# A change to a kernel

A Trainium2 kernel in raw Bass. Each change is traced through the code before it is run; then its result is given, and at the end why.

## The kernel

This version passes the check below. Parts that the changes do not touch are left out, as marked.

~~~python
from contextlib import ExitStack
import numpy as np
import concourse.bass as bass
from concourse import mybir
ALU = mybir.AluOpType
ACT = mybir.ActivationFunctionType
AX = mybir.AxisListType.X
F32 = mybir.dt.float32
BF16 = mybir.dt.bfloat16
F16 = mybir.dt.float16
I32 = mybir.dt.int32
U32 = mybir.dt.uint32
P = 128
N = 12500
E = 200000
D = 64
H = 4
HS = D // H
NT = 4
ET = 8
ED = 16
T = -(-N // P)
# ... lines 23 to 26 left out
J = -(-E // (P * C)) * C
NC = J // C
EP = P * J
# ... lines 30 to 34 left out
GRP = 14
assert T % GRP == 0
GROUPS = T // GRP
LNG = 8
LNGS = -(-T // LNG)
HOT = GROUPS * P
# ... lines 41 to 47 left out
BIG = 1e30
# ... lines 49 to 52 left out
G1 = 2 * D + 2
# ... lines 54 to 57 left out
BATCHES = -(-QUADS // BATCH)
ARENA = 25600
def wait(eng, sem, value):
    if isinstance(value, int) and value <= 0:
        return
    eng.wait_ge(sem, value)
    if not isinstance(value, int) and eng is CARRIER.get("sync"):
        eng.sem_inc(CARRIER["passed"], 1)
CARRIER = {}
def loop(eng, count, body):
    body(0)
    with eng.Fori(1, count) as i:
        body(i)
# ... lines 71 to 73 left out
def sl(i, scale, offset, size):
    start = i * scale + offset
    return slice(start, start + size) if isinstance(start, int) else bass.ds(start, size)
# ... lines 77 to 86 left out
    g.X = sb("X", [P, T, D])
    g.H = sb("Hn", [P, T, D])
    g.keep = sb("keep", [P, J])
# ... lines 90 to 92 left out
    g.spread = sb("spread", [P, J])
    g.first = sb("first", [P, 1], I32)
    g.first_s = sb("first_s", [P, 1], I32)
    g.fix = sb("fix", [P, 1], I32)
    g.start_i = sb("start_i", [P, T], I32)
    g.end_i = sb("end_i", [P, T], I32)
    g.deg = sb("deg", [P, T])
    g.onehot_type = sb("types", [P, T, NT])
    g.ident = sb("ident", [P, P])
# ... lines 102 to 109 left out
    g.W1 = sb("W1", [P, 132])
    g.w2row = sb("w2row", [P, D])
    g.a2row = sb("a2row", [P, D])
# ... lines 113 to 116 left out
    g.small = sb("small", [P, 8, T])
# ... lines 118 to 126 left out
    g.s_tab = dram("s_tab", [NP, 1])
    g.s_start = dram("s_start", [EP + NP, 1])
    g.tab0 = dram("tab0", [NP * ET, 2 * D])
    g.tab1 = dram("tab1", [NP, G1])
    g.tab3 = dram("tab3", [NP, D])
    g.rows0 = dram("rows0", [EP + P + 1, R0])
# ... lines 133 to 136 left out
def new_sem(nc, ctx, name):
    handle = ctx.enter_context(nc.semaphore(name))
    LAYER.append(handle)
    return handle
def pool_sem(g, name):
    return g.new_pool_sem(name)
# ... lines 143 to 145 left out
        def _(sp):
            for handle in LAYER:
                sp.sem_clear(handle)
    LAYER.clear()
LAYER = []
def view(g, at, *shape, dt=F32):
    n = int(np.prod(shape))
    if dt in (BF16, F16):
        ap = g.arena[:, at:at + -(-n // 2)].bitcast(dt)[:, 0:n]
        end = at + -(-n // 2)
    else:
        ap = g.arena[:, at:at + n]
        end = at + n
        if dt != F32:
            ap = ap.bitcast(dt)
    assert end <= ARENA, end
    if len(shape) == 2:
        ap = ap.rearrange("p (a b) -> p a b", b=shape[1])
    if len(shape) == 3:
        ap = ap.rearrange("p (a b c) -> p a b c", b=shape[1], c=shape[2])
    return ap, end
def halves(g):
    at = ARENA - J
    hi, at = view(g, at, J, dt=BF16)
    lo, at = view(g, at, J, dt=BF16)
# ... lines 171 to 173 left out
def load_phase(nc, ctx, g, a):
    sem = lambda n: new_sem(nc, ctx, "ld_" + n)
    s_pad, s_load, s_const, s_v, s_idx, s_zero = map(sem, ("pad", "load", "const", "v", "idx", "zero"))
    s_pe = sem("pe")
    at = 0
    dst, at = view(g, at, J, dt=I32)
    prev, at = view(g, at, J, dt=I32)
    et, at = view(g, at, J, dt=I32)
    src, idx8 = g.src[:, :], g.spread[:, :].bitcast(I32)
    zeros, at = view(g, at, J)
    ty, at = view(g, at, P, dt=I32)
    tyf, at = view(g, at, P)
    low, at = view(g, at, J, dt=I32)
    hi, lo = halves(g)
    att, at = view(g, at, ET, D)
    attT, at = view(g, at, ET, D)
    pri, at = view(g, at, ET)
    waT, at = view(g, at, 2 * D)
    iota_i, at = view(g, at, P, dt=I32)
    vecs, at = view(g, at, 8)
    a2cols, at = view(g, at, P)
    wraw, at = view(g, at, 2, D)
    nin = [0]
    with nc.psum_tensor("ld_att", [P, ET, D], F32) as ps_att, \
            nc.psum_tensor("ld_b", [P, ET, D], F32) as ps_b, \
            nc.psum_tensor("ld_w", [P, 512], F32) as ps_w, nc.Block() as block:
# ... lines 200 to 249 left out
        def _(act):
            act.wait_ge(s_pad, 1)
            n_zero = [0]
            def zero(out, in_):
                act.dma_start(out, in_).then_inc(s_zero, 16)
                n_zero[0] += 1
            zero(g.s_start[0:EP, :].rearrange("(p j) a -> p (j a)", p=P), zeros[:, 0:J])
            for rows, width in ((g.rows0, R0), (g.rows1, R1), (g.rows3, R3), (g.rows3b, D)):
                zero(rows[EP:EP + P, :], zeros[:, 0:width])
                zero(rows[EP + P:EP + P + 1, :], zeros[0:1, 0:width])
            act.wait_ge(s_zero, 16 * n_zero[0])
        @block.gpsimd
        def _(pool):
            pool.memset(g.ident[:, :], 0.0).then_inc(s_const, 1)
            pool.iota(iota_i, pattern=[[1, P]], base=0, channel_multiplier=0).then_inc(s_const, 1)
            pool.wait_ge(s_const, 2)
            pool.affine_select(out=g.ident[:, :], in_=g.ident[:, :], compare_op=ALU.not_equal, fill=1.0,
                               base=0, pattern=[[-1, P]], channel_multiplier=1).then_inc(s_const, 1)
# ... lines 268 to 367 left out
NORM_OPS = 8
def norm_buffers(g, at):
    xs, at = view(g, at, GRP, D)
    mean, at = view(g, at, GRP)
    var, at = view(g, at, GRP)
# ... lines 373 to 376 left out
    cols, full = sl(i, GRP, 0, GRP), [P, GRP, D]
# ... lines 378 to 398 left out
def scatter_starts(pool, g, rows, value, s_scat):
    for t in range(T):
        pool.indirect_dma_start(out=rows, out_offset=bass.IndirectOffsetOnAxis(ap=g.start_i[:, t:t + 1].bitcast(U32), axis=0),
                                in_=value(t), in_offset=None).then_inc(s_scat, 16)
def gather_ends(pool, g, rows, out, s_end, s_landed):
    def landed(step):
        pool.wait_ge(s_end[step % 2], 16 * GRP * (step // 2 + 1))
        pool.sem_inc(s_landed, 1)
    for step in range(T // GRP):
        for t in range(step * GRP, step * GRP + GRP):
            pool.indirect_dma_start(out=out(t), out_offset=None, in_=rows,
                                    in_offset=bass.IndirectOffsetOnAxis(ap=g.end_i[:, t:t + 1].bitcast(U32), axis=0))\
                .then_inc(s_end[step % 2], 16)
        if step:
            landed(step - 1)
    landed(T // GRP - 1)
def attention_nodes_phase(nc, ctx, g):
    sem = lambda n: new_sem(nc, ctx, "an_" + n)
    s_v, s_root, s_hm, s_tr, s_ht, s_kv, s_kvc, s_q, s_tab, s_tca, s_qdone, s_zero, s_blank = map(sem, (
        "v", "root", "masked", "turned", "turned_copied", "kv", "kv_copied", "q_copied", "tab", "tab_copied",
        "q_stored", "zeroed", "blank"))
    s_hot, s_cnt, s_pe, s_const, s_start, s_look, s_d = map(sem, (
        "hot", "cnt", "pe", "const", "starts", "ends_stored", "d"))
    s_lkd = pool_sem(g, "looked")
    s_scat = pool_sem(g, "scattered")
# ... lines 424 to 427 left out
    at = 0
    q, at = view(g, at, T, D)
    hm, at = view(g, at, GROUP, NT * D)
    ht, kv, tb = ([None] * 2 for _ in range(3))
    for b in range(2):
        ht[b], at = view(g, at, 2 * P)
        kv[b], at = view(g, at, P)
        tb[b], at = view(g, at, 2 * 512)
    zeros, at = view(g, at, C * D // 2)
    sq, _ = view(g, at, T, D)
# ... lines 438 to 444 left out
    tri, at = view(g, at, P)
    ones, at = view(g, at, P)
    node, at = view(g, at, T)
    node_i, at = view(g, at, T, dt=I32)
    part_i, at = view(g, at, 1, dt=I32)
    part, at = view(g, at, 1)
    look, at = view(g, at, 1, dt=I32)
    f, at = view(g, at, 8)
    assert at <= ARENA - J
    incl, tot, offs, start, has = (g.small[:, k, :] for k in range(3, 8))
    tab = g.tab0.rearrange("(t p e) c -> t p (e c)", p=P, e=ET)
    q_rows = g.q_start[0:EP, :].rearrange("(p c j) f -> p c (j f)", p=P, c=2 * NC)
    with ExitStack() as inner:
        bank = lambda n: inner.enter_context(nc.psum_tensor("an_" + n, [P, 512], F32))
        ps_c = bank("count")
        ps_t = bank("turn")
        ps_k = [bank(f"kv{b}") for b in range(2)]
        ps_b = [[bank(f"tab{b}{k}") for k in range(2)] for b in range(2)]
        block = inner.enter_context(nc.Block())
# ... lines 464 to 474 left out
            def body(i, n):
                wait(dve, s_tr, i * GROUP)
                v.tensor_tensor(hm[:, 0:n, :].rearrange("p a (k f) -> p a k f", k=NT),
                                g.H[:, sl(i, GROUP, 0, n), :].unsqueeze(2).to_broadcast([P, n, NT, D]),
                                g.onehot_type[:, sl(i, GROUP, 0, n), :].unsqueeze(3).to_broadcast([P, n, NT, D]),
                                ALU.mult).then_inc(s_hm, 1)
                for b in range(2):
                    wait(dve, s_cnt, i * 2 + (b - 1))
                    cols = sl(i, 2 * C, b * C, C)
                    v.tensor_tensor(hot_lo[b], g.iota_b[:, :].unsqueeze(1).to_broadcast([P, C, P]),
                                    lo[:, cols].unsqueeze(2).to_broadcast([P, C, P]), ALU.is_equal)
                    v.tensor_tensor(hot_hi[b], g.iota_b[:, 0:T].unsqueeze(1).to_broadcast([P, C, T]),
                                    hi[:, cols].unsqueeze(2).to_broadcast([P, C, T]), ALU.is_equal)\
                     .then_inc(s_hot, 1)
# ... lines 489 to 552 left out
            def body(i, n):
                for x in range(-2, n):
                    if x + 2 < n:
                        copy_turned(i, x + 2)
                    if 0 <= x + 1 < n:
                        copy_kv(i, x + 1)
                    if x >= 0:
                        copy_tab(i, x)
# ... lines 561 to 563 left out
            def turn(i, x):
                if x == 0:
                    pe.wait_ge(s_hm, i + 1)
                wait(pe, s_ht, i * GROUP + x)
                for k in range(2):
                    ins = nc.tensor.transpose(ps_t[:, k * P:k * P + P], hm[:, x, 2 * k * D:2 * k * D + 2 * D],
                                              g.ident[:, :])
                ins.then_inc(s_tr, 1)
# ... lines 572 to 615 left out
            def body(i, n):
                for k in range(4):
                    sp.dma_start(q_rows[:, sl(i, 4, k, 1), :].rearrange("p a n -> p (a n)"), zeros).then_inc(s_zero, 16)
                for x in range(n):
                    wait(sp, s_tca, i * GROUP + (x + 1))
                    sp.dma_start(tab[sl(i, GROUP, x, 1), :, :].rearrange("a p n -> (a p) n"), tb[x % 2])\
                      .then_inc(s_st[x % 2], 16)
# ... lines 623 to 664 left out
    for to, of in copies:
        ins = nc.scalar.copy(to, of)
    ins.then_inc(s_flags, 1)
def attention_edges_phase(nc, ctx, g):
    sem = lambda n: new_sem(nc, ctx, "ae_" + n)
    s_init, s_qe, s_prod, s_score, s_max, s_diff, s_args, s_exp, s_wtd, s_rows = map(sem, (
        "init", "q_spread", "products", "scores", "maxima", "diffs", "exp_args", "exps", "weighted",
        "rows"))
    s_qin, s_st = ([sem(n + str(b)) for b in range(2)] for n in ("q_in", "stored"))
    s_gath = [pool_sem(g, f"gathered{b}") for b in range(2)]
    s_first = pool_sem(g, "first")
    s_flags, s_den = sem("flags"), sem("weights")
    at = 0
# ... lines 678 to 682 left out
    a_, at = view(g, at, C, H)
    args_flat, at = view(g, at, 2 * C * H)
    args = args_flat.rearrange("p (a b h) -> p a b h", a=2, h=H)
    wts, at = view(g, at, C, H)
    q_rows = g.q_start[0:EP, :].rearrange("(p j) f -> p j f", p=P)
    with nc.psum_tensor("ae_keep", [P, J], F32) as keep, \
            nc.psum_tensor("ae_exps", [P, 2, C, H], F32) as exps, nc.Block() as block:
        decay, prob = exps[:, 0], exps[:, 1]
        @block.gpsimd
        def _(pool):
            pool.indirect_dma_start(out=qin[1][:, C - 1, :], out_offset=None, in_=g.q_tab,
                                    in_offset=bass.IndirectOffsetOnAxis(ap=g.first[:, 0:1].bitcast(U32), axis=0))\
                .then_inc(s_first, 16)
            gather_columns(pool, g.tab0, g.spread, kvr, s_gath, s_rows)
        @block.sync
        def _(sp):
            def body(i):
                for b in range(2):
                    wait(sp, s_qe, i * 2 + b)
                    wait(sp, s_prod, i * 2 + (b - 1))
                    sp.dma_start(qin[b], q_rows[:, sl(i, 2 * C, b * C, C), :]).then_inc(s_qin[b], 16)
            unroll(PAIRS, body)
            for b in range(2):
                wait(sp, s_st[b], 16 * PAIRS)
        @block.scalar
        def _(act):
            to_psum(nc, act, [(keep[:, :], g.keep[:, :])], s_flags)
            def body(i):
                for b in range(2):
                    act.wait_ge(s_args, i * 2 + (b + 1))
                    nc.scalar.activation(exps[:, :, :, :], args, ACT.Exp).then_inc(s_exp, 1)
                    nc.scalar.activation(wts, args[:, 1], ACT.Exp).then_inc(s_den, 1)
                    store_rows(act, i, b, g.rows0, R0, out, s_rows, s_st)
            unroll(PAIRS, body)
# ... lines 717 to 773 left out
def carry_phase(nc, ctx, g, tag, rows, width, last, soft, peak=None):
    sem = lambda n: new_sem(nc, ctx, tag + "_" + n)
    s_v, s_pe, s_a, s_put = map(sem, ("v", "pe", "a", "put"))
    s_row = pool_sem(g, "fixed_rows")
    at = ARENA - 13 * (P + 2)
    bufs = []
    for _ in range(11):
        x, at = view(g, at, P + 1)
        bufs.append(x)
    rep, carry_m, carry_s, decay, own, own_s, back_m, back_s, top, row_rep, peak_carry = bufs
    row, _ = view(g, ARENA - 13 * (P + 2) - 140, width)
    with nc.psum_tensor(tag + "_t", [P, 512], F32) as ps, nc.psum_tensor(tag + "_b", [P, 512], F32) as pb, \
            nc.Block() as block:
        first, count = soft[0:2]
        group2 = peak if soft and peak else None
        @block.gpsimd
        def _(pool):
            fix = bass.IndirectOffsetOnAxis(ap=g.fix[:, 0:1].bitcast(U32), axis=0)
            pool.indirect_dma_start(out=row, out_offset=None, in_=rows, in_offset=fix)\
                .then_inc(s_row, 16)
            pool.wait_ge(s_put, 1)
            pool.indirect_dma_start(out=rows, out_offset=fix, in_=row, in_offset=None).then_inc(s_row, 16)
            pool.wait_ge(s_row, 32)
# ... lines 797 to 805 left out
        def _(pe):
            nc.tensor.transpose(ps[0:count, 0:P], last[:, 0:count], g.ident[:, :])
            pe.wait_ge(s_v, 2)
            nc.tensor.transpose(ps[0:count, P:2 * P], rep[:, 0:count], g.ident[:, :])
            if group2:
                k0, k = group2
                nc.tensor.transpose(ps[0:k, 2 * P:3 * P], last[:, k0:k0 + k], g.ident[:, :]).then_inc(s_pe, 1)
            else:
                nc.tensor.transpose(ps[0:count, 2 * P:3 * P], last[:, 0:count], g.ident[:, :]).then_inc(s_pe, 1)
            pe.wait_ge(s_v, 9)
            nc.tensor.transpose(pb[:, 0:count], carry_m[0:count, 0:P], g.ident[0:count, 0:count])
            ins = nc.tensor.transpose(pb[:, P:P + count], carry_s[0:count, 0:P], g.ident[0:count, 0:count])
            if group2:
                ins = nc.tensor.transpose(pb[:, 2 * P:2 * P + k], peak_carry[0:k, 0:P], g.ident[0:k, 0:k])
            ins.then_inc(s_pe, 1)
        @block.scalar
        def _(act):
            act.wait_ge(s_v, 6)
            nc.scalar.activation(decay[0:count, 0:P], decay[0:count, 0:P], ACT.Exp)
            nc.scalar.activation(own[0:count, 0:P], own[0:count, 0:P], ACT.Exp).then_inc(s_a, 1)
            act.wait_ge(s_v, 12)
            nc.scalar.activation(back_m[:, 0:count], back_m[:, 0:count], ACT.Exp)
            nc.scalar.activation(row_rep[:, 0:count], row_rep[:, 0:count], ACT.Exp).then_inc(s_a, 1)
        @block.vector
        def _(dve):
# ... lines 831 to 836 left out
            v.tensor_tensor_scan(out=carry_m[0:count, 1:P + 1], data0=g.penT[0:count, :],
                                 data1=ps[0:count, P:2 * P], initial=-BIG, op0=ALU.add, op1=ALU.max)\
             .then_inc(s_v, 1)
            if group2:
                k = group2[1]
                v.tensor_tensor_scan(out=peak_carry[0:k, 1:P + 1], data0=g.penT[0:k, :],
                                     data1=ps[0:k, 2 * P:3 * P], initial=-BIG, op0=ALU.add, op1=ALU.max)
# ... lines 844 to 854 left out
            v.tensor_tensor_scan(out=carry_s[0:count, 1:P + 1], data0=decay[0:count, 0:P],
                                 data1=own_s[0:count, 0:P], initial=0.0, op0=ALU.mult, op1=ALU.add)\
# ... lines 857 to 866 left out
            dve.wait_ge(s_a, 2)
            v.tensor_tensor(row[:, 0:count], row[:, 0:count], row_rep[:, 0:count], ALU.mult)
            v.tensor_tensor(back_s[:, 0:count], pb[:, P:P + count], back_m[:, 0:count], ALU.mult).then_inc(s_v, 1)
            dve.wait_ge(s_v, 13)
            if group2:
# ... lines 872 to 900 stand in the diff
                dve.wait_ge(s_v, i * 3 + 2)
                v.tensor_tensor(msg.rearrange("p t (h d) -> p t h d", h=H),
# ... lines 903 to 931 stand in the diff
                for k in range(4):
# ... lines 933 to 942 stand in the diff
                            c = 2 * (x % 2) + k
                            ins = nc.tensor.matmul(ps_o[half][:, at_:at_ + D], ht[y % 2][:, c * P:c * P + P],
# ... lines 945 to 951 stand in the diff
        for y in range(n):
            act.wait_ge(s_tr, i * n + (y + 1))
            if not free:
                wait(act, s_mm, i * n + max(y - 1, 0))
            copy(y).then_inc(s_ht, 1)
        return
    def turn_next(y):
        if y == 0:
            pe.wait_ge(s_ready, i + 1)
        wait(pe, s_ht, i * n + max(y - 1, 0))
        turn(y).then_inc(s_tr, 1)
    turn_next(0)
    for y in range(n):
        if y + 1 < n:
# ... lines 966 to 1064 stand in the diff
        "init", "scores", "maxima", "diffs", "exp_args", "exps", "weighted", "rows"))
    s_st = [sem("stored" + str(b)) for b in range(2)]
    s_gath = [pool_sem(g, f"gathered{b}") for b in range(2)]
    at = 0
    rin, out = ([None] * 2 for _ in range(2))
    for b in range(2):
        rin[b], at = view(g, at, C, G1)
        out[b], at = view(g, at, C, R1)
    e, at = view(g, at, C)
    u, at = view(g, at, C)
    args, at = view(g, at, 2, C)
# ... lines 1076 to 1090 stand in the diff
        def _(act):
            to_psum(nc, act, [(pen[:, :], g.pen[:, :]), (more[:, 0:J], g.pre[:, :])], s_flags)
            def body(i):
                for b in range(2):
                    act.wait_ge(s_args, i * 2 + (b + 1))
                    nc.scalar.activation(exps, args, ACT.Exp).then_inc(s_exp, 1)
                    nc.scalar.activation(wts, args[:, 1], ACT.Exp).then_inc(s_den, 1)
                    store_rows(act, i, b, g.rows1, R1, out, s_rows, s_st)
            unroll(PAIRS, body)
        @block.vector
        def _(dve):
# ... lines 1102 to 1107 stand in the diff
                for b in range(2):
                    o, before, r = out[b], out[1 - b], rin[b]
                    cols = sl(i, 2 * C, b * C, C)
                    c = i * 2 + b
                    pre = more[:, cols]
                    dve.wait_ge(s_gath[b], i * (16 * C) + 16 * C)
                    v.tensor_tensor(e, r[:, :, 2 * D], pre, ALU.mult)
                    v.tensor_tensor(u, r[:, :, 2 * D + 1], pre, ALU.mult)
                    v.tensor_tensor(r[:, :, D:2 * D], r[:, :, D:2 * D],
                                    pre.unsqueeze(2).to_broadcast([P, C, D]), ALU.mult).then_inc(s_x, 1)
                    dve.wait_ge(s_x, c * 3 + 1)
                    v.tensor_tensor(e, e, g.spread[:, cols], ALU.add).then_inc(s_x, 1)
                    dve.wait_ge(s_x, c * 3 + 2)
                    v.scalar_tensor_tensor(out=e, in0=e, scalar=0.01, in1=e, op0=ALU.mult, op1=ALU.max)\
                     .then_inc(s_x, 1)
                    dve.wait_ge(s_x, c * 3 + 3)
                    wait(dve, s_st[b], i * 16)
                    wait(dve, s_rows, c)
                    v.tensor_tensor_scan(out=o[:, :, M], data0=pen[:, cols], data1=e,
                                         initial=before[:, C - 1, M:M + 1], op0=ALU.add, op1=ALU.max)\
# ... lines 1128 to 1135 left out
                    for f in range(D):
                        v.tensor_tensor_scan(out=o[:, :, GM + f], data0=pen[:, cols], data1=r[:, :, D + f],
                                             initial=before[:, C - 1, GM + f:GM + f + 1], op0=ALU.add, op1=ALU.max)
                    v.tensor_tensor_scan(out=o[:, :, U], data0=g.keep[:, cols], data1=u,
                                         initial=before[:, C - 1, U:U + 1], op0=ALU.mult, op1=ALU.add)
                    dve.wait_ge(s_exp, c + 1)
                    v.tensor_tensor(r[:, :, 0:D], r[:, :, 0:D], prob.unsqueeze(2).to_broadcast([P, C, D]), ALU.mult)\
                     .then_inc(s_wtd, 1)
                    dve.wait_ge(s_den, c + 1)
                    v.tensor_tensor_scan(out=o[:, :, DEN], data0=decay, data1=wts,
                                         initial=before[:, C - 1, DEN:DEN + 1], op0=ALU.mult, op1=ALU.add)
                    dve.wait_ge(s_wtd, c + 1)
                    for f in range(D):
                        ins = v.tensor_tensor_scan(out=o[:, :, f], data0=decay, data1=r[:, :, f],
                                                   initial=before[:, C - 1, f:f + 1], op0=ALU.mult, op1=ALU.add)
                    ins.then_inc(s_rows, 1)
            unroll(PAIRS, body)
    return out[1]
def gated_end_phase(nc, ctx, g, a, agg):
    sem = lambda n: new_sem(nc, ctx, "po_" + n)
    s_v, s_a, s_n, s_root, s_g, s_gsum = map(sem, ("v", "a", "norm", "root", "g", "g_sums"))
    s_pad, s_load, s_tabd, s_sin, s_w, s_prep = map(sem, ("pad", "load", "tabd", "spread_in", "w", "prepared"))
    s_scan, s_d, s_hot, s_hot_lo, s_stat, s_cnt = map(sem, ("spread", "data", "hot", "hot_lo", "stationary", "counted"))
    s_piece, s_left = sem("pieces"), sem("left")
    s_away, s_hot2 = sem("distances"), sem("hot_act")
    s_u, s_upd = sem("u"), sem("updates")
    s_x, s_mean, s_sub, s_sq, s_var, s_sd, s_rstd, s_h, s_tab = map(sem, (
        "x", "mean", "centred", "squares", "var", "deviation", "rstd", "h", "tab"))
    s_end = [pool_sem(g, f"ends{n}") for n in range(GROUPS)]
    s_scat, s_first = pool_sem(g, "scattered"), pool_sem(g, "first")
    full = [P, GRP, D]
    OPS = 10
    at = T * R1
    prod, at = view(g, at, GRP, D)
    rden, at = view(g, at, GRP)
    deg1, at = view(g, at, GRP)
    mean, at = view(g, at, GRP)
    gate, at = view(g, at, GRP)
    norm, at = norm_buffers(g, at)
    early = at
    at = early
    hi, at = view(g, at, J)
    lo, at = view(g, at, J, dt=BF16)
    w6, at = view(g, at, J)
    iota_hi, at = view(g, at, HOT, dt=F16)
    iota_lo, at = view(g, at, GRP, C, dt=BF16)
    second, at = view(g, at, D)
    mask, at = view(g, at, GRP)
    fv, at = view(g, at, 1)
    one, at = view(g, at, 1)
# ... lines 1186 to 1190 left out
    tile, at = view(g, 0, J, dt=I32)
    grp, at = view(g, at, J, dt=I32)
    low, at = view(g, at, J, dt=I32)
    scaled, at = view(g, at, J, dt=I32)
    assert at <= early
    ring, at = view(g, 0, RING, HOT, dt=BF16)
# ... lines 1197 to 1206 left out
    at = 0
    u_sb, at = view(g, at, GROUPS, P)
# ... lines 1209 to 1216 left out
        bank = lambda n: inner.enter_context(nc.psum_tensor("po_" + n, [P, 512], F32))
        ps_u = inner.enter_context(nc.psum_tensor("po_u", [P, 2, 512], F32))
        ps_x = [inner.enter_context(nc.psum_tensor(f"po_x{b}", [P, 2, 512], F32)) for b in range(2)]
        half = HOT // 2
        block = inner.enter_context(nc.Block())
# ... lines 1222 to 1522 left out
def conv_layer(nc, ctx, g, a, k, out_rows):
    sem = lambda n: new_sem(nc, ctx, f"cv{k}_" + n)
    s_init, s_flags, s_rows = map(sem, ("init", "flags", "rows"))
    s_scaled, s_tr, s_ht, s_mm, s_z = map(sem, ("scaled", "turned", "turned_copied", "multiplied", "z"))
# ... lines 1527 to 1532 left out
    s_end = [pool_sem(g, f"ends{n}") for n in range(BATCHES)]
    width = R3 if k == 0 else D
    table_rows = g.rows3 if k == 0 else g.rows3b
    K_Z = D if k == 0 else K17
    K_T = K17 if k == 0 else D
    at = 0
    rin, rows, ea, hd, ht = ([None] * 2 for _ in range(5))
# ... lines 1540 to 1542 left out
        rows[b], at = view(g, at, C, width)
    for b in range(2):
        ea[b], at = view(g, at, C, ED)
    z, at = view(g, at, T, D)
    for b in range(2):
        hd[b], at = view(g, at, K17)
        ht[b], at = view(g, at, QUAD * P)
    carry, at = view(g, at, P + 1)
# ... lines 1551 to 1558 left out
    with ExitStack() as inner:
# ... lines 1560 to 1565 left out
        def _(pool):
            gather_columns(pool, g.tab3, g.src, rin, s_gath, s_rows)
            fix = bass.IndirectOffsetOnAxis(ap=g.fix[:, 0:1].bitcast(U32), axis=0)
            for b in range(2):
                pool.wait_ge(s_st[b], 16 * PAIRS)
            pool.indirect_dma_start(out=row, out_offset=None, in_=table_rows, in_offset=fix).then_inc(s_row, 16)
            pool.wait_ge(s_put, 1)
            pool.indirect_dma_start(out=table_rows, out_offset=fix, in_=row, in_offset=None).then_inc(s_row, 16)
            pool.wait_ge(s_row, 32)
            pool.wait_ge(s_last, 1)
            for n in range(BATCHES):
                for t in range(*batch_tiles(n)):
                    ends = bass.IndirectOffsetOnAxis(ap=g.end_i[:, t:t + 1].bitcast(U32), axis=0)
                    pool.indirect_dma_start(out=cat[:, t, 0:width], out_offset=None, in_=table_rows, in_offset=ends)\
                        .then_inc(s_end[n], 16)
# ... lines 1581 to 1661 left out
        def _(pe):
            def turn(t):
                b = t % 2
                pe.wait_ge(s_scaled, t + 1)
                wait(pe, s_ht, t - 1)
                nc.tensor.transpose(ps_t[b][0:K_Z, 0:P], hd[b][:, 0:K_Z], g.ident[:, :]).then_inc(s_tr, 1)
            turn(0)
            for t in range(T):
# ... lines 1670 to 1672 left out
                pe.wait_ge(s_ht, t + 1)
                wait(pe, s_z, t - 1)
                nc.tensor.matmul(ps_o[b][:, 0:D], ht[b][0:K_Z, 0:P], g.Wz[0:K_Z, k, :], start=True, stop=True)\
                  .then_inc(s_mm, 1)
            pe.wait_ge(s_rows, NC)
            pe.wait_ge(s_ht, T)
            nc.tensor.transpose(ps_t[0][0:width, 0:P], last, g.ident[:, :]).then_inc(s_last, 1)
            pe.wait_ge(s_chain, 2)
            nc.tensor.transpose(ps_t[1][:, 0:width], carry[0:width, 0:P], g.ident[0:width, 0:width]).then_inc(s_back, 1)
# ... lines 1682 to 1685 left out
            def turn_rows(q):
                tiles = quad_tiles(q)
                pe.wait_ge(s_end[q // BATCH], 16 * (batch_tiles(q // BATCH)[1] - batch_tiles(q // BATCH)[0]))
# ... lines 1689 to 1693 left out
            for q in range(QUADS):
# ... lines 1695 to 1698 left out
                for x, t in enumerate(quad_tiles(q)):
                    ins = nc.tensor.matmul(ps_o[q % 2][:, x * D:x * D + D], ht[q % 2][0:K_T, x * P:x * P + P],
# ... lines 1701 to 1703 left out
        def _(dve):
# ... lines 1705 to 1708 left out
            v.memset(rows[1][:, C - 1, :], 0.0).then_inc(s_init, 1)
            dve.wait_ge(s_init, 1)
            dve.wait_ge(s_flags, 1)
            for c in range(NC):
                b = c % 2
                cols = slice(c * C, c * C + C)
                before = rows[1 - b]
                dve.wait_ge(s_gath[b], (c // 2 + 1) * 16 * C)
                wait(dve, s_st[b], c // 2 * 16)
                wait(dve, s_rows, c)
                if k == 0:
                    dve.wait_ge(s_ea[b], 16 * sum(2 + (LAST > x * C) for x in range(b, c + 1, 2)))
                    for f in range(ED):
                        v.tensor_tensor_scan(out=rows[b][:, :, D + f], data0=keep[:, cols], data1=ea[b][:, :, f],
                                             initial=before[:, C - 1, D + f:D + f + 1], op0=ALU.mult, op1=ALU.add)
                for f in range(D):
                    ins = v.tensor_tensor_scan(out=rows[b][:, :, f], data0=keep[:, cols], data1=rin[b][:, :, f],
                                               initial=before[:, C - 1, f:f + 1], op0=ALU.mult, op1=ALU.add)
                ins.then_inc(s_rows, 1)
            dve.wait_ge(s_last, 1)
            v.tensor_tensor_scan(out=carry[0:width, 1:P + 1], data0=g.allT[0:width, :], data1=ps_t[0][0:width, 0:P],
                                 initial=0.0, op0=ALU.mult, op1=ALU.add).then_inc(s_chain, 1)
# ... lines 1731 to 1735 left out
            v.tensor_tensor(row, row, ps_t[1][:, 0:width], ALU.add).then_inc(s_put, 1)
            dve.wait_ge(s_z, T)
            if k == 2:
                v.tensor_tensor(z, z, g.X[:, :, :], ALU.add).then_inc(s_zx, 1)
                dve.wait_ge(s_zx, 1)
            for q in range(QUADS):
                tiles = quad_tiles(q)
                cols = slice(tiles[0], tiles[-1] + 1)
                dve.wait_ge(s_cmm, q + 1)
                ins = v.tensor_tensor((g.H if k < 2 else g.X)[:, cols, :].rearrange("p t f -> p (t f)"),
                                      z[:, cols, :].rearrange("p t f -> p (t f)"),
                                      ps_o[q % 2][:, 0:len(tiles) * D], ALU.add).then_inc(s_sum, 1)
                if k == 0:
                    v.tensor_copy(g.E17[:, cols, 0:ED], cat[:, cols, D:D + ED])
def graph_layers(nc, a, out):
    with ExitStack() as whole:
        g = alloc(nc, whole)
        CARRIER["sync"] = nc.sync
        CARRIER["passed"] = whole.enter_context(nc.semaphore("sync_passed"))
        with ExitStack() as ctx:
            load_phase(nc, ctx, g, a)
            clear_semaphores(nc)
        with ExitStack() as ctx:
            attention_nodes_phase(nc, ctx, g)
            last = attention_edges_phase(nc, ctx, g)[:, C - 1, :]
            agg, _ = view(g, 0, T, R0)
            last = keep_last(nc, g, last, R0)
# ... lines 1763 to 1772 stand in the diff
            carry_phase(nc, ctx, g, "e1", g.rows1, R1, last,
                       soft=(0, D + 2, [(D + 2, 0, D + 1), (None, D + 1, 1)]), peak=(D + 3, D))
            gated_end_phase(nc, ctx, g, a, agg)
            clear_semaphores(nc)
        for k in range(3):
            with ExitStack() as ctx:
                conv_layer(nc, ctx, g, a, k, out)
                clear_semaphores(nc)
def keep_last(nc, g, last, width):
    to, _ = view(g, ARENA - 13 * (P + 2) - 140 - 140, width)
    with nc.Block() as block:
        @block.vector
        def _(dve):
            nc.vector.tensor_copy(to, last)
# ... lines 1787 to 1806 left out
~~~

## The check

Each version is built for the chip and then run in the instruction-level simulator with its race detector on. The run must end, and the outputs must be finite and agree with the reference within bounds. A version can fail by a data race, a semaphore race, a deadlock, NaN or inf, wrong values, a read of memory that it has not written, or a refusal by the build. The simulator fills memory that was never written with NaN and refuses most reads of bytes that still belong to an earlier tile.

## Change 1, to the kernel above

~~~diff
--- before.py
+++ after.py
@@ -872,29 +872,61 @@
                 k0, k = group2
                 v.tensor_tensor(row[:, k0:k0 + k], row[:, k0:k0 + k], pb[:, 2 * P:2 * P + k], ALU.max)
             v.tensor_tensor(row[:, 0:count], row[:, 0:count], back_s[:, 0:count], ALU.add).then_inc(s_put, 1)
-def attention_out_phase(nc, ctx, g, agg):
+def attention_end_phase(nc, ctx, g, agg):
     sem = lambda n: new_sem(nc, ctx, "ao_" + n)
     s_v, s_hm, s_tr, s_ht, s_mm, s_x = map(sem, ("v", "masked", "turned", "turned_copied", "multiplied", "x"))
-    s_landed, s_n, s_root = sem("landed"), sem("norm"), sem("root")
-    s_end = [pool_sem(g, f"ends{b}") for b in range(2)]
+    s_n, s_root, s_dot, s_s2 = map(sem, ("norm", "root", "dots", "s2"))
+    s_htr, s_hht, s_hmm, s_rows, s_gate, s_tab, s_tabd = map(sem, (
+        "h_turned", "h_copied", "h_multiplied", "table_rows", "gate", "tab", "tabd"))
+    s_end = [pool_sem(g, f"ends{n}") for n in range(GROUPS)]
+    g.s_scattered = pool_sem(g, "scattered")
+    W = 132
+    HALF = GRP // 2
     at = T * R0
     hm, at = view(g, at, GRP, NT * D)
-    ht = [None] * 2
+    ht, hht, rows = ([None] * 2 for _ in range(3))
     for b in range(2):
         ht[b], at = view(g, at, 4 * P)
+        hht[b], at = view(g, at, 2 * P)
+        rows[b], at = view(g, at, GRP, W)
     den, at = view(g, at, GRP, H)
     msg, at = view(g, at, GRP, D)
+    dots, at = view(g, at, GRP, D)
     norm, at = norm_buffers(g, at)
+    s2 = g.small[:, 6, :]
     with ExitStack() as inner:
-        ps_t = [inner.enter_context(nc.psum_tensor(f"ao_t{b}", [P, 512], F32)) for b in range(2)]
-        ps_o = [inner.enter_context(nc.psum_tensor(f"ao_o{b}", [P, 512], F32)) for b in range(2)]
+        bank = lambda n: inner.enter_context(nc.psum_tensor("ao_" + n, [P, 512], F32))
+        ps_t, ps_o, ps_ht, ps_r = ([bank(f"{n}{b}") for b in range(2)] for n in ("t", "o", "ht", "r"))
         block = inner.enter_context(nc.Block())
+        @block.gpsimd
+        def _(pool):
+            for i in range(GROUPS):
+                for t in range(i * GRP, i * GRP + GRP):
+                    at = bass.IndirectOffsetOnAxis(ap=g.end_i[:, t:t + 1].bitcast(U32), axis=0)
+                    pool.indirect_dma_start(out=agg[:, t, :], out_offset=None, in_=g.rows0, in_offset=at)\
+                        .then_inc(s_end[i], 16)
+            for i in range(GROUPS):
+                pool.wait_ge(s_s2, i + 1)
+                for t in range(i * GRP, i * GRP + GRP):
+                    at = bass.IndirectOffsetOnAxis(ap=g.start_i[:, t:t + 1].bitcast(U32), axis=0)
+                    pool.indirect_dma_start(out=g.s_start, out_offset=at, in_=s2[:, t:t + 1], in_offset=None)\
+                        .then_inc(g.s_scattered, 16)
+        @block.sync
+        def _(sp):
+            for i in range(GROUPS):
+                wait(sp, s_rows, HALF * (i + 1))
+                sp.dma_start(g.tab1.rearrange("(t p) f -> p t f", p=P)[:, i * GRP:i * GRP + GRP, :], rows[i % 2][:, :, 0:G1])\
+                  .then_inc(s_tab, 16)
+            wait(sp, s_s2, GROUPS)
+            sp.dma_start(g.s_tab.rearrange("(p t) a -> p (t a)", p=P), s2).then_inc(s_tabd, 16)
+            wait(sp, s_tab, 16 * GROUPS)
+            wait(sp, s_tabd, 16)
         @block.vector
         def _(dve):
             v = nc.vector
             def take(i):
-                cols = sl(i, GRP, 0, GRP)
-                dve.wait_ge(s_landed, i + 1)
+                cols = slice(i * GRP, i * GRP + GRP)
+                dve.wait_ge(s_end[i], 16 * GRP)
                 v.tensor_scalar(den, agg[:, cols, D:D + H], 1e-30, None, ALU.max).then_inc(s_v, 1)
                 dve.wait_ge(s_v, i * 3 + 1)
                 v.reciprocal(den, den).then_inc(s_v, 1)
@@ -903,29 +935,57 @@
                                 agg[:, cols, 0:D].rearrange("p t (h d) -> p t h d", h=H),
                                 den.unsqueeze(3).to_broadcast([P, GRP, H, HS]), ALU.mult).then_inc(s_v, 1)
                 dve.wait_ge(s_v, i * 3 + 3)
-                wait(dve, s_tr, i * (GRP // 2))
+                wait(dve, s_tr, i * HALF)
                 v.tensor_tensor(hm.rearrange("p a (k f) -> p a k f", k=NT),
                                 msg.unsqueeze(2).to_broadcast([P, GRP, NT, D]),
-                                g.onehot_type[:, sl(i, GRP, 0, GRP), :].unsqueeze(3).to_broadcast([P, GRP, NT, D]),
+                                g.onehot_type[:, cols, :].unsqueeze(3).to_broadcast([P, GRP, NT, D]),
                                 ALU.mult).then_inc(s_hm, 1)
             def give(i):
+                cols = slice(i * GRP, i * GRP + GRP)
                 for b in range(2):
-                    dve.wait_ge(s_mm, i * (GRP // 2) + (4 + 3 * b))
-                    xt = g.X[:, sl(i, GRP, b * (GRP // 2), GRP // 2), :].rearrange("p a f -> p (a f)")
-                    v.tensor_tensor(xt, xt, ps_o[b][:, 0:GRP // 2 * D], ALU.add).then_inc(s_x, 1)
+                    dve.wait_ge(s_mm, i * HALF + (4 + 3 * b))
+                    xt = g.X[:, i * GRP + b * HALF:i * GRP + (b + 1) * HALF, :].rearrange("p a f -> p (a f)")
+                    v.tensor_tensor(xt, xt, ps_o[b][:, 0:HALF * D], ALU.add).then_inc(s_x, 1)
                 dve.wait_ge(s_x, i * 2 + 2)
                 norm_cols(nc, dve, g, i, norm, s_n, s_root)
-            take_give(dve, take, give)
-        @block.gpsimd
-        def _(pool):
-            gather_ends(pool, g, g.rows0, lambda t: agg[:, t, :], s_end, s_landed)
+                dve.wait_ge(s_n, (i + 1) * NORM_OPS)
+                v.tensor_tensor(dots, g.H[:, cols, :], g.a2row[:, :].unsqueeze(1).to_broadcast([P, GRP, D]), ALU.mult)\
+                 .then_inc(s_dot, 1)
+                dve.wait_ge(s_dot, i + 1)
+                v.tensor_reduce(s2[:, cols], dots, AX, ALU.add).then_inc(s_s2, 1)
+            def keep_gate(i):
+                dve.wait_ge(s_rows, HALF * (i + 1))
+                v.tensor_copy(g.small[:, 7, i * GRP:i * GRP + GRP], rows[i % 2][:, :, 131]).then_inc(s_gate, 1)
+            take(0)
+            for i in range(GROUPS):
+                if i + 1 < GROUPS:
+                    take(i + 1)
+                if i >= 2:
+                    keep_gate(i - 2)
+                give(i)
+            keep_gate(GROUPS - 2)
+            keep_gate(GROUPS - 1)
         @block.scalar
         def _(act):
-            def body(i):
+            def rows_of_group(i):
+                for y in range(HALF):
+                    n = i * HALF + y
+                    act.wait_ge(s_htr, n + 1)
+                    wait(act, s_hmm, n - 1)
+                    nc.scalar.copy(hht[y % 2][0:D, :], ps_ht[y % 2][0:D, 0:2 * P]).then_inc(s_hht, 1)
+                    act.wait_ge(s_hmm, n + 1)
+                    if y == 0:
+                        wait(act, s_tab, 16 * (i - 1))
+                        wait(act, s_gate, i - 1)
+                    nc.scalar.copy(rows[i % 2][:, 2 * y:2 * y + 2, :].rearrange("p a f -> p (a f)"),
+                                   ps_r[y % 2][:, 0:2 * W]).then_inc(s_rows, 1)
+            for i in range(GROUPS):
                 turn_pairs(None, act, i, None, None, lambda y: nc.scalar.copy(ht[y % 2], ps_t[y % 2][:, :]),
                            s_hm, s_tr, s_ht, s_mm)
+                if i:
+                    rows_of_group(i - 1)
                 norm_root(nc, act, i, norm, s_n, s_root)
-            loop(act, T // GRP, body)
+            rows_of_group(GROUPS - 1)
         @block.tensor
         def _(pe):
             def turn(y):
@@ -933,10 +993,10 @@
                     ins = nc.tensor.transpose(ps_t[y % 2][:, k * P:k * P + P],
                                               hm[:, 2 * y + k // 2, k % 2 * P:k % 2 * P + P], g.ident[:, :])
                 return ins
-            def body(i):
+            def out_of_group(i):
                 def multiply(y):
                     for x in (2 * y, 2 * y + 1):
-                        half, at_ = x // (GRP // 2), x % (GRP // 2) * D
+                        half, at_ = x // HALF, x % HALF * D
                         if at_ == 0:
                             wait(pe, s_x, i * 2 + (half - 1))
                         for k in range(2):
@@ -945,7 +1005,31 @@
                                                    g.Wout[:, k, :], start=(k == 0), stop=(k == 1))
                     return ins
                 turn_pairs(pe, None, i, turn, multiply, None, s_hm, s_tr, s_ht, s_mm)
-            loop(pe, T // GRP, body)
+            def rows_of_group(i):
+                pe.wait_ge(s_n, (i + 1) * NORM_OPS)
+                def turn_h(y):
+                    n = i * HALF + y
+                    wait(pe, s_hht, n - 1)
+                    t = i * GRP + 2 * y
+                    for b in range(2):
+                        ins = nc.tensor.transpose(ps_ht[y % 2][0:D, b * P:b * P + P], g.H[:, t + b, :], g.ident[:, :])
+                    ins.then_inc(s_htr, 1)
+                turn_h(0)
+                for y in range(HALF):
+                    n = i * HALF + y
+                    if y + 1 < HALF:
+                        turn_h(y + 1)
+                    pe.wait_ge(s_hht, n + 1)
+                    wait(pe, s_rows, n - 1)
+                    for b in range(2):
+                        ins = nc.tensor.matmul(ps_r[y % 2][:, b * W:b * W + W], hht[y % 2][0:D, b * P:b * P + P], g.W1[0:D, :],
+                                               start=True, stop=True)
+                    ins.then_inc(s_hmm, 1)
+            for i in range(GROUPS):
+                out_of_group(i)
+                if i:
+                    rows_of_group(i - 1)
+            rows_of_group(GROUPS - 1)
 def turn_pairs(pe, act, i, turn, multiply, copy, s_ready, s_tr, s_ht, s_mm, free=False):
     n = GRP // 2
     if act is not None:
@@ -966,99 +1050,6 @@
             turn_next(y + 1)
         pe.wait_ge(s_ht, i * n + (y + 1))
         multiply(y).then_inc(s_mm, 1)
-def take_give(dve, take, give):
-    take(0)
-    with dve.Fori(1, T // GRP) as i:
-        take(i)
-        give(i - 1)
-    give(T // GRP - 1)
-def spread_steps_pool(pool, g, value, s_tabd, s_scat, s_first, first_val):
-    scatter_starts(pool, g, g.s_start, lambda t: value[:, t:t + 1], s_scat)
-    pool.wait_ge(s_tabd, 16)
-    pool.indirect_dma_start(out=first_val, out_offset=None, in_=g.s_tab,
-                            in_offset=bass.IndirectOffsetOnAxis(ap=g.first_s[:, 0:1].bitcast(U32), axis=0))\
-        .then_inc(s_first, 16)
-    pool.wait_ge(s_scat, 16 * T)
-def gated_nodes_phase(nc, ctx, g):
-    sem = lambda n: new_sem(nc, ctx, "gn_" + n)
-    s_v, s_h, s_tr, s_ht, s_mm, s_n, s_tab, s_tabd, s_sin = map(sem, (
-        "v", "h", "turned", "turned_copied", "multiplied", "n", "tab", "tabd", "spread_in"))
-    s_scat, s_first = pool_sem(g, "scattered"), pool_sem(g, "first")
-    W = 132
-    at = 0
-    nodes, at = view(g, at, T, W)
-    hc, at = view(g, at, GRP * D)
-    ht = [None] * 2
-    for b in range(2):
-        ht[b], at = view(g, at, P)
-    fv, at = view(g, at, 1)
-    dots, at = view(g, at, T, D)
-    s2 = g.small[:, 6, :]
-    with ExitStack() as inner:
-        ps_t = [inner.enter_context(nc.psum_tensor(f"gn_t{b}", [P, 512], F32)) for b in range(2)]
-        ps_o = [inner.enter_context(nc.psum_tensor(f"gn_o{b}", [P, 512], F32)) for b in range(4)]
-        block = inner.enter_context(nc.Block())
-        @block.vector
-        def _(dve):
-            v = nc.vector
-            v.tensor_tensor(dots, g.H[:, :, :], g.a2row[:, :].unsqueeze(1).to_broadcast([P, T, D]), ALU.mult)\
-             .then_inc(s_v, 1)
-            dve.wait_ge(s_v, 1)
-            v.tensor_reduce(s2, dots, AX, ALU.add).then_inc(s_v, 1)
-            def take(i):
-                wait(dve, s_tr, i * (GRP // 2))
-                v.tensor_copy(hc, g.H[:, sl(i, GRP, 0, GRP), :].rearrange("p a f -> p (a f)")).then_inc(s_h, 1)
-            loop(dve, T // GRP, take)
-            dve.wait_ge(s_n, T // 2)
-            v.tensor_copy(g.small[:, 7, :], nodes[:, :, 131])
-            dve.wait_ge(s_first, 16)
-            dve.wait_ge(s_sin, 16)
-            v.tensor_tensor_scan(out=g.spread[:, :], data0=g.keep[:, :], data1=g.spread[:, :], initial=fv,
-                                 op0=ALU.mult, op1=ALU.add)
-        @block.scalar
-        def _(act):
-            def body(i):
-                def give(y):
-                    act.wait_ge(s_mm, i * (GRP // 2) + (y + 1))
-                    for b in range(2):
-                        ins = nc.scalar.copy(nodes[:, sl(i, GRP, 2 * y + b, 1), :].rearrange("p a f -> p (a f)"),
-                                             ps_o[2 * (y % 2) + b][:, 0:W])
-                    ins.then_inc(s_n, 1)
-                def copy(y):
-                    if y:
-                        give(y - 1)
-                    return nc.scalar.copy(ht[y % 2], ps_t[y % 2][:, 0:P])
-                turn_pairs(None, act, i, None, None, copy, s_h, s_tr, s_ht, s_mm, free=True)
-                give(GRP // 2 - 1)
-            loop(act, T // GRP, body)
-        @block.tensor
-        def _(pe):
-            def turn(y):
-                return nc.tensor.transpose(ps_t[y % 2][:, 0:P], hc[:, 2 * y * D:2 * y * D + P], g.ident[:, :])
-            def body(i):
-                def multiply(y):
-                    wait(pe, s_n, i * (GRP // 2) + max(y - 1, 0))
-                    for b in range(2):
-                        r = slice(b * D, b * D + D)
-                        ins = nc.tensor.matmul(ps_o[2 * (y % 2) + b][:, 0:W], ht[y % 2][r, :], g.W1[r, :],
-                                               start=True, stop=True)
-                    return ins
-                turn_pairs(pe, None, i, turn, multiply, None, s_h, s_tr, s_ht, s_mm)
-            loop(pe, T // GRP, body)
-        @block.sync
-        def _(sp):
-            wait(sp, s_v, 2)
-            sp.dma_start(g.s_tab.rearrange("(p t) a -> p (t a)", p=P), s2).then_inc(s_tabd, 16)
-            wait(sp, s_scat, 16 * T)
-            sp.dma_start(g.spread[:, :], g.s_start[0:EP, :].rearrange("(p j) a -> p (j a)", p=P)).then_inc(s_sin, 16)
-            wait(sp, s_n, T // 2)
-            sp.dma_start(g.tab1.rearrange("(t p) f -> p t f", p=P), nodes[:, :, 0:G1]).then_inc(s_tab, 16)
-            wait(sp, s_tab, 16)
-            wait(sp, s_tabd, 16)
-        @block.gpsimd
-        def _(pool):
-            pool.wait_ge(s_v, 2)
-            spread_steps_pool(pool, g, s2, s_tabd, s_scat, s_first, fv)
 def gated_edges_phase(nc, ctx, g):
     sem = lambda n: new_sem(nc, ctx, "ge_" + n)
     s_init, s_x, s_max, s_diff, s_args, s_exp, s_wtd, s_rows = map(sem, (
@@ -1076,15 +1067,22 @@
     wts, at = view(g, at, C)
     DEN, U, M, GM = D, D + 1, D + 2, D + 3
     s_flags, s_den = sem("flags"), sem("weights")
+    s_first, s_sin, s_spread = pool_sem(g, "first"), sem("spread_in"), sem("spread")
+    fv, at = view(g, at, 1)
     with nc.psum_tensor("ge_pen", [P, J], F32) as pen, nc.psum_tensor("ge_pre", [P, J + 2 * C], F32) as more, \
             nc.Block() as block:
         exps = more[:, J:J + 2 * C].rearrange("p (a b) -> p a b", a=2)
         decay, prob = exps[:, 0], exps[:, 1]
         @block.gpsimd
         def _(pool):
+            pool.indirect_dma_start(out=fv, out_offset=None, in_=g.s_tab,
+                                    in_offset=bass.IndirectOffsetOnAxis(ap=g.first_s[:, 0:1].bitcast(U32), axis=0))\
+                .then_inc(s_first, 16)
             gather_columns(pool, g.tab1, g.src, rin, s_gath, s_rows)
         @block.sync
         def _(sp):
+            sp.wait_ge(g.s_scattered, 16 * T)
+            sp.dma_start(g.spread[:, :], g.s_start[0:EP, :].rearrange("(p j) a -> p (j a)", p=P)).then_inc(s_sin, 16)
             for b in range(2):
                 wait(sp, s_st[b], 16 * PAIRS)
         @block.scalar
@@ -1102,6 +1100,11 @@
             v = nc.vector
             v.memset(out[1][:, C - 1, 0:M], 0.0)
             v.memset(out[1][:, C - 1, M:R1], -BIG).then_inc(s_init, 1)
+            dve.wait_ge(s_first, 16)
+            dve.wait_ge(s_sin, 16)
+            v.tensor_tensor_scan(out=g.spread[:, :], data0=g.keep[:, :], data1=g.spread[:, :], initial=fv,
+                                 op0=ALU.mult, op1=ALU.add).then_inc(s_spread, 1)
+            dve.wait_ge(s_spread, 1)
             dve.wait_ge(s_init, 1)
             dve.wait_ge(s_flags, 1)
             def body(i):
@@ -1763,10 +1766,9 @@
             carry_phase(nc, ctx, g, "e0", g.rows0, R0, last,
                        soft=(0, D + H, [(D + H + h, h * HS, HS) for h in range(H)]
                              + [(D + H + h, D + h, 1) for h in range(H)]))
-            attention_out_phase(nc, ctx, g, agg)
+            attention_end_phase(nc, ctx, g, agg)
             clear_semaphores(nc)
         with ExitStack() as ctx:
-            gated_nodes_phase(nc, ctx, g)
             last = gated_edges_phase(nc, ctx, g)[:, C - 1, :]
             agg, _ = view(g, 0, T, R1)
             last = keep_last(nc, g, last, R1)
~~~

### Trace

1. The hunks in order.
 - `attention_out_phase` becomes `attention_end_phase`: seven `s_end` semaphores, `g.s_scattered`, buffers `hht`, `rows` [14, 132] twice, `dots`, and eight PSUM banks t, o, ht, r.
 - Pool: gathers per group, then scatters of `s2` into `g.s_start`. SP: seven stores of `rows[i % 2]` into `g.tab1`, all on `s_tab`, then `g.s_tab`.
 - DVE: unrolled take/give, the `dots` reduction and `keep_gate`. ACT and PE: `rows_of_group`, one group late.
 - `take_give`, `spread_steps_pool` and `gated_nodes_phase` go.
 - `gated_edges_phase` gains the `fv` gather, the `g.spread` load and the scan. The driver calls follow.

2. Numbers. T = 98, GRP = 14, GROUPS = 7, HALF = 7. PSUM: 4 pairs of [P, 512] F32 is 8 banks of 2 KiB, the exact capacity. `ps_r` uses 264 of 512 columns and `ps_ht` 256. The arena starts at 98 * R0. R0 is not printed; the carry tuple indexes up to D + 2H, so 72 is plausible, giving 7056. Adding 3584, 1024, 512, 3696, 56, 896 and 896 gives 17720 before the norm buffers, far from 25600.

3. Operands. `transpose(ps_ht[..][0:D, ...], g.H[:, t + b, :], ident)` turns [128, 64] into [64, 128]. The matmul takes `hht[0:D, 128]` against `g.W1[0:D, :]`, K = 64, N = 132, fp32 in one bank. The two `start=True` matmuls share a bank, but each is complete alone and their columns are disjoint, so cleared bits harm nothing. ACT writes `hht` and `rows` in SBUF; Pool touches no PSUM.

4. Can the engines wait in a circle? DVE: take(0), take(1), give(0), take(2), give(1), take(3), keep_gate(0), give(2). PE: out(0), out(1), rows(0), out(2), rows(1). ACT: pairs(0), root(0), pairs(1), rows(0), root(1). take(2) needs `s_tr` >= 14, from PE out(1), which needs `s_hm` >= 2 and `s_x` >= 2 from give(0). give(0) needs `s_mm` 7 and root(0); both come earlier. give(1) needs root(1), behind ACT rows(0), which needs PE rows(0), which needs `s_n` >= 8 from give(0). keep_gate(0) needs `s_rows` >= 7, already posted before root(1).

5. Middle and end. ACT rows(3) before root(4) needs `s_gate` >= 2; keep_gate(1) ran at DVE i = 3. Last: ACT rows(6) needs `s_gate` >= 5, given by keep_gate(4) at i = 6, and `s_tab` >= 80. keep_gate(6) needs `s_rows` 49. No circle.

6. HALF is odd, so y = 6 and the next group's y = 0 both use index 0. For n = 7 PE waits `s_rows >= n - 1` = 6, but the previous reader of `ps_r[0]` is copy n = 6, which makes it 7. Is the matmul free to overwrite? Its other wait, `pe.wait_ge(s_hht, n + 1)` = 8, is met by an ACT copy issued after that row copy on a strict FIFO engine, with a whole turn_pairs between. `hht[0]` is covered by ACT's own earlier `act.wait_ge(s_hmm, n + 1)` = 7, and `ps_ht[0]` by PE's earlier wait for `s_hht` 7.

7. Reuse of `rows[i % 2]` by ACT. Column 131 is read by `keep_gate(i - 2)`, covered by `wait(act, s_gate, i - 1)`. Columns 0 to 129 are read by the SP store, guarded by `wait(act, s_tab, 16 * (i - 1))`. Which increments can meet this?
 - SP issues store i as soon as `wait(sp, s_rows, HALF * (i + 1))` passes. Nothing makes it wait for store i - 1.
 - At i = 2, ACT has completed rows(1), so `s_rows` = 14. SP may have store 0 (from `rows[0]`) and store 1 (from `rows[1]`) in flight, both `.then_inc(s_tab, 16)`.
 - ACT waits for 16, wanting store 0. The count can be reached by, say, 12 parts of store 0 and 4 of store 1.

8. Does a queue order close this? Both are SP DMAs. The Trainium skill's DMA page on bandwidth and descriptors says completion is not FIFO per issuing engine: each participating engine posts its own +1, and two DMAs in flight on one semaphore can pass a wait for the first before it has landed; it asks for one semaphore per in-flight slot. No other wait separates them: DVE and PE never wait on `s_tab`, and `s_rows` only shows that the source was filled. From i = 3 on the same holds with stores 1 and 2 against 32.

9. The neighbouring code splits by parity in these places: `s_st[x % 2]` for `tb[x % 2]` stores, `s_qin[b]`, and the removed `s_end[step % 2]`. The single `s_tab` in the removed phase carried one DMA, so it was not exposed. Here a partial-count wait sits over seven DMAs. SP's final wait for 112 is the full total and is sound.

10. Other semaphores. Each `s_end[i]` carries 14 gathers and is waited at 224, its total. `g.s_scattered` is waited at 1568 = 16 * 98, also the total, but in the next phase after `clear_semaphores(nc)`. That loop clears handles in LAYER; `new_pool_sem` is not printed, so whether this one is cleared is undecided.

11. `gated_edges_phase`. SP loads `g.spread` after all scatters; DVE waits `s_first` and `s_sin`, scans, and waits `s_spread` before `g.spread[:, cols]` is read. `fv` reads `g.s_tab`, whose store was waited through `s_tabd`. The removed waits for 16 * T and `s_tabd` are thus replaced. `dots` has its read-after-write wait on `s_dot`; the scatters of `s2` wait on `s_s2`.

12. Weighing. Deadlock, space, PSUM and values trace clean. The fault is the wait on `s_tab` in ACT's `rows_of_group`, first at i = 2, which increments of store 0 and store 1 can jointly meet. The overwrite of `rows[0]` under store 0 is its data-side consequence; the ambiguous wait comes first. A semaphore race is the forecast, the remaining doubt being whether the detector treats two stores of one queue as ordered.

Verdict before the run: it fails with a semaphore race (chance of passing: 22 in 100).

### Result

The version failed with a semaphore race.

~~~text
SemaphoreRace: Activation (I-13042) waits for semaphore $171 ao_tab >= 16, which can be met by SP (I-12616) (incremented it to 16) and also by SP (I-12618) (incremented it to 32): on hardware the wait may pass after either.
~~~

## Trying a fix

Step 7 found this fault: the message's Activation wait `ao_tab >= 16` is ACT's `wait(act, s_tab, 16 * (i - 1))` at i = 2, and the SP increments to 16 and 32 are stores 0 and 1. A repair can count each `rows` buffer's stores separately.

~~~diff
--- before.py
+++ after.py
@@ -877,6 +877,7 @@
     s_v, s_hm, s_tr, s_ht, s_mm, s_x = map(sem, ("v", "masked", "turned", "turned_copied", "multiplied", "x"))
     s_n, s_root, s_dot, s_s2 = map(sem, ("norm", "root", "dots", "s2"))
-    s_htr, s_hht, s_hmm, s_rows, s_gate, s_tab, s_tabd = map(sem, (
-        "h_turned", "h_copied", "h_multiplied", "table_rows", "gate", "tab", "tabd"))
+    s_htr, s_hht, s_hmm, s_rows, s_gate, s_tabd = map(sem, (
+        "h_turned", "h_copied", "h_multiplied", "table_rows", "gate", "tabd"))
+    s_tab = [sem(f"tab{b}") for b in range(2)]
     s_end = [pool_sem(g, f"ends{n}") for n in range(GROUPS)]
     g.s_scattered = pool_sem(g, "scattered")
@@ -917,8 +918,9 @@
                 wait(sp, s_rows, HALF * (i + 1))
                 sp.dma_start(g.tab1.rearrange("(t p) f -> p t f", p=P)[:, i * GRP:i * GRP + GRP, :], rows[i % 2][:, :, 0:G1])\
-                  .then_inc(s_tab, 16)
+                  .then_inc(s_tab[i % 2], 16)
             wait(sp, s_s2, GROUPS)
             sp.dma_start(g.s_tab.rearrange("(p t) a -> p (t a)", p=P), s2).then_inc(s_tabd, 16)
-            wait(sp, s_tab, 16 * GROUPS)
+            for b in range(2):
+                wait(sp, s_tab[b], 16 * ((GROUPS + 1 - b) // 2))
             wait(sp, s_tabd, 16)
         @block.vector
@@ -976,5 +978,5 @@
                     act.wait_ge(s_hmm, n + 1)
                     if y == 0:
-                        wait(act, s_tab, 16 * (i - 1))
+                        wait(act, s_tab[i % 2], 16 * (i // 2))
                         wait(act, s_gate, i - 1)
                     nc.scalar.copy(rows[i % 2][:, 2 * y:2 * y + 2, :].rearrange("p a f -> p (a f)"),
~~~

Before group i, exactly i // 2 stores have used its parity, and store i follows ACT's wait through `s_rows`. No later same-parity store can therefore meet that wait. SP's final totals are 64 and 48, for four and three stores. The patch adds one semaphore and no space. The main remaining risk is a fault the first one hid, especially `g.s_scattered` crossing `clear_semaphores`, whose pool-semaphore handling is not printed. Chance of passing: 82 in 100.

The patched version passed the check.

The pass confirms that one semaphore per `rows` buffer ends the reported race, and no hidden fault showed; the patched version was not run on a chip. The patch cures the fault: it adds one semaphore, and stores of opposite parity may still overlap. The printed code shows no other wait to mend.

## Why change 1 failed

For a wait for at least a count, an increment that it did not count is safe when ordered after the wait, or after the increments that the wait counted. Store 1's increments were ordered after neither. Before the change, every row had its own place in `nodes`, and one store followed all the copies, so no `rows` buffer was reused under a store. A chip could put wrong rows in `g.tab1` (not run).

The trace in hindsight. Steps 7 and 8 decided it.

Step 8 is false in "From i = 3 on the same holds with stores 1 and 2 against 32": that fits i = 3 alone; i = 4 waits for 48, with stores 2 and 3.

Step 9 is false in "the removed `s_end[step % 2]`": that line stays in `gather_ends`; what goes is this phase's call of it and its two `ends` semaphores.

Step 2 guessed R0 as 72, and step 10 left `new_pool_sem` open. The result settles step 12's doubt: the detector does not order the two SP stores. The patched version's pass settles space, and, for the simulator only, the step 10 clear.

To carry over. When one bulk store is split into several DMAs from alternating buffers, check, for each wait for less than the full total, that every increment it does not count is ordered after the wait or after the increments it counts. The skill asks for one semaphore per in-flight slot.
